# A change to a kernel

A Trainium2 kernel in raw Bass. Each change is traced through the code before it is run; then its result is given, and at the end why.

## The inputs

From the reference program:

~~~python
kernel_name = 'mk_lm_tower_d4_tok_ids768_r4_a88902'
~~~

The reference program's inputs, by name, type and shape:

~~~text
x: int32 [16, 128]
L0_tok_token_emb_table: float32 [119547, 192]
L0_tok_token_type_emb_table: float32 [2, 192]
L0_tok_full_position_emb_table: float32 [128, 192]
L0_attn_Wq: float32 [192, 192]
L0_attn_bq: float32 [192]
L0_attn_Wk: float32 [192, 192]
L0_attn_bk: float32 [192]
L0_attn_Wv: float32 [192, 192]
L0_attn_bv: float32 [192]
L0_ffn_router_w: float32 [16, 192]
L0_ffn_w1: float32 [192, 3072]
L0_ffn_w2: float32 [3072, 192]
L1_attn_norm_w: float32 [192]
L1_attn_norm_b: float32 [192]
L1_attn_in_w: float32 [768, 192]
L1_attn_conv_w: float32 [384, 4]
L1_attn_conv_b: float32 [384]
L1_attn_xproj_w: float32 [44, 384]
L1_attn_dt_w: float32 [384, 12]
L1_attn_dt_b: float32 [384]
L1_attn_A_log: float32 [384, 16]
L1_attn_D: float32 [384]
L1_attn_out_w: float32 [192, 384]
L1_ffn_Wr: float32 [8, 192]
L1_ffn_W1: float32 [8, 768, 192]
L1_ffn_b1: float32 [8, 768]
L1_ffn_W2: float32 [8, 192, 768]
L1_ffn_b2: float32 [8, 192]
L1_ffn_sW1: float32 [768, 192]
L1_ffn_sb1: float32 [768]
L1_ffn_sW2: float32 [192, 768]
L1_ffn_sb2: float32 [192]
L2_attn_w_qkv: float32 [576, 192]
L2_attn_b_qkv: float32 [576]
L2_attn_w_proj: float32 [192, 192]
L2_attn_b_proj: float32 [192]
L2_ffn_P: float32 [8, 192, 16]
L2_ffn_C: float32 [8, 64, 16]
L2_ffn_W1: float32 [8, 64, 16, 32]
L2_ffn_b1: float32 [8, 64, 32]
L2_ffn_W2: float32 [8, 64, 32, 16]
L2_ffn_b2: float32 [8, 64, 16]
L2_ffn_G1: float32 [128, 64]
L2_ffn_g1b: float32 [64]
L2_ffn_G2: float32 [64, 192]
L2_ffn_g2b: float32 [192]
L3_attn_w_qkv: float32 [192, 2304]
L3_attn_scale: float32 [12]
L3_attn_w_out: float32 [768, 192]
L3_attn_b_out: float32 [192]
L3_ffn_switch_w: float32 [192, 8]
L3_ffn_switch_b: float32 [8]
L3_ffn_w1: float32 [8, 192, 768]
L3_ffn_b1: float32 [8, 768]
L3_ffn_w2: float32 [8, 768, 192]
L3_ffn_b2: float32 [8, 192]
~~~

## The kernel

This version passes the check below. Parts that the changes do not touch are left out, as marked.

~~~python
from contextlib import ExitStack
import concourse.bass as bass
from concourse import mybir
F32 = mybir.dt.float32
BF16 = mybir.dt.bfloat16
I32 = mybir.dt.int32
I16 = mybir.dt.int16
BF16_ONE = 0x3F80
ALU = mybir.AluOpType
ACT = mybir.ActivationFunctionType
AX = mybir.AxisListType
P = 128
NB = 16
D = 192
DC = 96
# ... lines 16 to 18 left out
T = NB * P
LN_EPS = 1e-5
BIG = 3.0e38
RND = 1.5 * 2.0 ** 23
LN2_HI, LN2_LO = 0.693359375, -2.12194440e-4
class Chain:
    def __init__(self, eng, sem):
        self.eng, self.sem, self.base, self.n = eng, sem, 0, 0
    def round(self, i, per_round, before=0):
        assert self.n == before
        self.base, self.n = before + i * per_round, 0
        self.per_round = per_round
    def end_round(self, before=0):
        assert self.n == self.per_round, self.n
        self.n = before
    def after(self, rounds):
        self.base, self.n = rounds * self.per_round, 0
    def step(self, ins):
        self.n += 1
        ins.then_inc(self.sem, 1)
        self.eng.wait_ge(self.sem, self.base + self.n)
# ... lines 40 to 50 left out
    def sb(self, name, shape, dt=F32):
        return self.ctx.enter_context(self.nc.sbuf_tensor(f"{self.name}_{name}", shape, dt))
    def psum(self, name, shape, dt=F32):
        return self.ctx.enter_context(self.nc.psum_tensor(f"{self.name}_{name}", shape, dt))
    def sem(self, name):
        self.sems.append(self.nc.alloc_semaphore(f"{self.name}_{name}"))
        return self.sems[-1]
    def block(self):
        return self.ctx.enter_context(self.nc.Block())
def along(ap, axis, shape):
    return ap.unsqueeze(axis).to_broadcast(shape)
# ... lines 62 to 71 left out
        ids_in, consts_in, rows_in = s.sem("ids_in"), s.sem("consts_in"), s.sem("rows_in")
# ... lines 73 to 134 left out
        tot, runs = s.sb("tot", [P, NB]), s.sb("runs", [P, NB, D // 16])
# ... lines 136 to 139 left out
        rows = [s.sb(f"rows{i}", [P, GS, D]) for i in range(2)]
# ... lines 141 to 148 left out
        w_in, dve, var_ready, std_ready = s.sem("w_in"), s.sem("dve"), s.sem("var_ready"), s.sem("std_ready")
# ... lines 150 to 264 left out
def gate_stage(nc, m, a, name, E, top, tie, soft_first, bias=None, keep_probs=False, keep_rank=False):
# ... lines 266 to 271 left out
        whole, part, bits = s.sb("whole", [P, NB, E]), s.sb("part", [P, NB, E]), s.sb("bits", [P, NB, E], I32)
        work = s.sb("work", [P, 2, NB, E, E])
        tie_sb = s.sb("tie", [P, E, E])
        bias_sb = s.sb("bias", [P, E])
# ... lines 276 to 312 left out
def experts_stage(nc, m, a, name, tiles, func, w1, w2):
    E, NT = len(tiles), sum(tiles)
# ... lines 315 to 317 left out
        w1_sb = s.sb("w1", [DC, 2, NT, P])
# ... lines 319 to 323 left out
        w_in, xg_ready = s.sem("w_in"), s.sem("xg_ready")
# ... lines 325 to 390 left out
KX = DC + 1
W1_COLS, W2_COLS = 2 * F3 * P, (F3 + 1) * D
XRING, ORING = 6, 4
EARLY = 2
XW = D + 1
def grouped_stage(nc, m, a):
    with Stage(nc, "gr") as s:
        w1 = s.sb("w1", [KX, E3, W1_COLS])
# ... lines 399 to 406 left out
        later = s.sb("later", [P, P], BF16)
# ... lines 408 to 410 left out
        runs = s.sb("runs", [P, E3, NB])
# ... lines 412 to 416 left out
        total = s.sb("total", [P, E3], BF16)
        n_tiles, ends, starts = (s.sb(n, [P, E3]) for n in ("n_tiles", "ends", "starts"))
        slot = s.sb("slot", [P, E3, NB])
        mine = s.sb("mine", [P, NB, E3])
# ... lines 421 to 426 left out
        rows = [s.sb(f"rows{i}", [P, XW]) for i in range(XRING)]
        xs = [s.sb(f"xs{i}", [KX, 2, P]) for i in range(2)]
# ... lines 429 to 441 left out
        rows_in = [s.sem(f"rows_in{i}") for i in range(XRING)]
        stored = [s.sem(f"stored{i}") for i in range(ORING)]
        back = [s.sem(f"back{b}") for b in range(NB)]
        block = s.block()
        x_rows = m.slot_scratch.rearrange("(i p) d -> i p d", p=P)
        o_rows = m.home_scratch[0:2 * T].rearrange("(t p k) d -> t p k d", p=P, k=2)
        @block.sync
        def _(sp):
            for dst, src in ((later[:].bitcast(I16), "later"), (marks[:], "tile_marks"), (tiles[:], "tile_ids"),
                             (runs[:], "tile_runs"), (homes[:], "tile_homes")):
# ... lines 452 to 458 stand in the diff
                if i >= XRING:
                    sp.wait_ge(turned, i - XRING + 1)
                    sp.wait_ge(stored[(i - XRING) % ORING], 16 * ((i - XRING) // ORING + 1))
                sp.dma_start(rows[i % XRING][:], x_rows[i]).then_inc(rows_in[i % XRING], 16)
            sp.wait_ge(w2_ready, NT3)
            for i in range(ORING):
                sp.wait_ge(stored[i], 16 * len(range(i, NT3, ORING)))
# ... lines 466 to 468 left out
        def _(pool):
# ... lines 470 to 474 left out
            for x in xs:
                nc.gpsimd.memset(x[DC:KX], 1.0).then_inc(cleared, 1)
            pool.wait_ge(cleared, 2)
            for k in range(2):
# ... lines 479 to 481 left out
                for b in range(NB):
                    nc.gpsimd.indirect_dma_start(m.slot_scratch,
# ... lines 484 to 490 stand in the diff
                e = pool.value_load(expert_i[0:1, i:i + 1], min_val=0, max_val=E3 - 1)
# ... lines 492 to 495 left out
                nc.gpsimd.tensor_copy(w1c[i % 2].rearrange("k c f p -> k (c f p)"),
                                      w1[:, bass.ds(e, 1), :].rearrange("k a c -> k (a c)")).then_inc(w1_ready, 1)
# ... lines 498 to 683 left out
HG, HJ = 3, 4
def retention_stage(nc, m, a, scratch):
    with Stage(nc, "ret") as s:
# ... lines 687 to 694 left out
        xs = s.sb("xs", [DC, 2, P])
# ... lines 696 to 704 left out
        back = s.sb("back", [P, NB, D])
# ... lines 706 to 708 left out
        w_in, xs_ready, proj_ready = s.sem("w_in"), s.sem("xs_ready"), s.sem("proj_ready")
        qkv_ready, sc_ready, ret_ready = s.sem("qkv_ready"), s.sem("sc_ready"), s.sem("ret_ready")
        o_ready, rs_ready, mean_ready = s.sem("o_ready"), s.sem("rs_ready"), s.sem("mean_ready")
        rsq_ready, var_ready, eps_added = s.sem("rsq_ready"), s.sem("var_ready"), s.sem("eps_added")
        std_ready, normed, stored = s.sem("std_ready"), s.sem("normed"), s.sem("stored")
# ... lines 714 to 746 left out
            def scores(b):
                pe.wait_ge(qkv_ready, b + 1)
                pe.wait_ge(ret_ready, b)
                for g in range(HG):
                    for j in range(HJ):
                        at = slice(32 * j, 32 * j + HD0)
                        last = nc.tensor.matmul(sc[:, j, g * P:(g + 1) * P], k[at, g, :], q[at, g, :],
                                                start=True, stop=True)
                last.then_inc(sc_ready, 1)
            def outputs(b, par):
                pe.wait_ge(ret_ready, b + 1)
                pe.wait_ge(normed, b)
                for g in range(HG):
                    for j in range(HJ):
                        hd = slice((g * HJ + j) * HD0, (g * HJ + j + 1) * HD0)
                        last = nc.tensor.matmul(o_ps[:, hd], ret[:, j, g * P:(g + 1) * P],
                                                kv[par][:, D + hd.start:D + hd.stop], start=True, stop=True)
                last.then_inc(o_ready, 1)
                pe.wait_ge(rs_ready, b + 1)
                nc.tensor.matmul(o_ps[:, 256:256 + H0], mean_w[:], rs[:], start=True, stop=True)\
                    .then_inc(mean_ready, 1)
                pe.wait_ge(rsq_ready, b + 1)
                nc.tensor.matmul(o_ps[:, 288:288 + H0], mean_w[:], rsq[:], start=True, stop=True)\
                    .then_inc(var_ready, 1)
# ... lines 771 to 788 left out
        def _(v):
# ... lines 790 to 797 left out
            def sequence(b, par, more=True):
# ... lines 799 to 810 left out
                heads = [P, H0, HD0]
# ... lines 812 to 834 left out
SLOT_P, SLOT_T = 108, 3
SLOTS = SLOT_P * SLOT_T
E7, F7 = 8, 6
N_ABOVE = 3
def switch_stage(nc, m, a):
    with Stage(nc, "sw") as s:
        w1 = s.sb("w1", [DC, 2, E7 * F7, P])
        w2 = s.sb("w2", [P, E7 * F7, D])
        b1 = s.sb("b1", [P, E7 * F7])
# ... lines 844 to 855 stand in the diff
        start = s.sb("start", [P, NB])
        weight = s.sb("weight", [P, NB])
# ... lines 858 to 868 stand in the diff
        col_ps, cnt_ps = up[0], up[1]
        x_rows = m.switch_scratch[0:E7 * SLOTS].rearrange("(e p t) d -> e p (t d)", p=SLOT_P, t=SLOT_T)
        o_rows = m.out_scratch[0:E7 * SLOTS].rearrange("(e p t) d -> e p (t d)", p=SLOT_P, t=SLOT_T)
        (turned, copied, key_out, key_in, consts_in, zeroed, w_in, compared, counted, placed, scattered,
# ... lines 873 to 879 stand in the diff
        @block.sync
# ... lines 881 to 887 stand in the diff
            sp.dma_start(p_row[:], m.key_scratch.rearrange("b s -> (b s)").partition_broadcast(P))\
                .then_inc(key_in, 16)
            sp.dma_start(w1[:], a["L3_w1"]).then_inc(w_in, 16)
            sp.dma_start(b1[:], a["L3_b1"]).then_inc(w_in, 16)
# ... lines 892 to 906 stand in the diff
            pool.wait_ge(placed, 1)
            for b in range(NB):
                nc.gpsimd.indirect_dma_start(m.switch_scratch,
                                             bass.IndirectOffsetOnAxis(ap=slot_in[:, b:b + 1], axis=0),
                                             m.xn[:, b, :], None).then_inc(scattered, 16)
            pool.wait_ge(placed, 2)
            for i in range(2):
                pool.wait_ge(stored[i], 16 * E7 // 2)
# ... lines 915 to 919 left out
        def _(pe):
            nc.tensor.transpose(col_ps[0:NB, 0:P], m.prob_max[:], m.ident[:]).then_inc(turned, 1)
            pe.wait_ge(zeroed, 1)
            nc.tensor.matmul(cnt_ps[:, 0:NB * E7], m.ones[0:SLOT_P, :], zero[:], start=True, stop=False)
            for j in range(NB):
                pe.wait_ge(compared, j + 1)
                for t in range(NB):
                    last = nc.tensor.matmul(cnt_ps[:, t * E7:(t + 1) * E7], above[j % N_ABOVE][:, t * P:(t + 1) * P],
                                            route[:, j, :], start=False,
# ... lines 929 to 940 stand in the diff
                pe.wait_ge(kept_x, e + 1)
# ... lines 942 to 983 left out
        def _(v):
            c = Chain(v, dve)
            full, flat = [P, NB, E7], [P, NB, D]
            c.step(nc.vector.tensor_copy(route[:], m.chosen[:]))
            v.wait_ge(consts_in, 48)
            c.step(nc.vector.tensor_tensor(count[:], m.chosen[:], along(base[:], 1, full), ALU.mult))
            c.step(nc.vector.tensor_reduce(start[:], count[:], AX.X, ALU.add))
            v.wait_ge(key_in, 16)
            for j in range(NB):
# ... lines 993 to 1007 stand in the diff
            c.step(nc.vector.tensor_reduce(rank[:], count[:], AX.X, ALU.add))
            c.step(nc.vector.tensor_scalar(keep[:], rank[:], CAP - 0.5, None, ALU.is_lt))
# ... lines 1010 to 1014 left out
            c.step(nc.vector.tensor_tensor(start[:], start[:], keep[:], ALU.mult))
# ... lines 1016 to 1023 stand in the diff
                    v.wait_ge(up_ready, F7 * (e - 1))
                nc.vector.tensor_copy(xs[e % 2][:], tr[:, :, 0:SLOTS]).then_inc(kept_x, 1)
            def keep_o(e):
                v.wait_ge(dn_ready, e + 1)
                if e >= 2:
                    v.wait_ge(stored[e % 2], 16 * (e // 2))
# ... lines 1030 to 1043 left out
SS, SR, SM, SH, SG = 8, 16, 64, 32, 64
SK = 4
ET = P // SH
HT = SM // ET
# ... lines 1048 to 1056 left out
HOLD = 3
class Own:
    def __init__(self, eng, sem):
        self.eng, self.sem, self.n = eng, sem, 0
# ... lines 1061 to 1066 left out
    def step(self, ins):
        self.need(self.mark(ins))
# ... lines 1069 to 1072 left out
W_CUT = 512
# ... lines 1074 to 1103 left out
        total = s.sb("total", [P, GS * SS])
# ... lines 1105 to 1113 left out
        w1 = wt[1][:].rearrange("p n t -> p (n t)").bitcast(F32).rearrange("p (h f) -> p h f", h=2)
# ... lines 1115 to 1443 left out
            def add_out(g, i):
                n = tail_turn(g) + 1 + i
                v.wait_ge(misc_ready, n + 1)
                at = m.h[:, g * GS + 2 * i:g * GS + 2 * i + 2, :].rearrange("p t d -> p (t d)")
                nc.vector.tensor_tensor(at, at, misc[:, 0:2 * D], ALU.add).then_inc(misc_kept, 1)
# ... lines 1449 to 1525 left out
CP = 96
# ... lines 1527 to 1537 left out
def mamba_stage(nc, m, a):
    NIT = ROUNDS_M * DS
    with Stage(nc, "mam") as s:
# ... lines 1541 to 1690 left out
            def outputs(g, i):
                pe.wait_ge(finished, 2 * g + 2)
                for t in range(2):
                    at = (2 * i + t) * P
                    for j in range(2 * MC):
                        last = nc.tensor.matmul(misc[:, t * D:(t + 1) * D], ys[:, j // MC, j % MC, at:at + P],
                                                out_w[:, j % MC, :], start=(j == 0), stop=(j == 2 * MC - 1))
                last.then_inc(misc_ready, 1)
# ... lines 1699 to 1846 left out
        def _(v):
# ... lines 1848 to 1868 left out
            def add_out(g, i, n):
                v.wait_ge(misc_ready, n + 1)
                at = m.h[:, g * MS + 2 * i:g * MS + 2 * i + 2, :].rearrange("p t d -> p (t d)")
                nc.vector.scalar_tensor_tensor(at, misc[:, 0:2 * D], 0.5, at, ALU.mult, ALU.add)\
                    .then_inc(misc_kept, 1)
# ... lines 1874 to 1895 left out
def s_l1attn(nc, m, a):
    norm_stage(nc, m, a, "n2", want_xn=True)
    norm_stage(nc, m, a, "n2b", src=m.xn, affine=("M_norm_w", "M_norm_b"), add_src=True)
    mamba_stage(nc, m, a)
H3, HD3 = 12, 64
# ... lines 1901 to 1906 stand in the diff
        wq = s.sb("wq", [DC, 2, H3 * HD3])
        wk = s.sb("wk", [DC, 2, H3 * HD3])
# ... lines 1909 to 2002 stand in the diff
                pe.wait_ge(out_kept, b)
                for i in range(HP):
# ... lines 2005 to 2037 stand in the diff
                act.wait_ge(ot_ready, b + 1)
                nc.scalar.activation(ot[:].rearrange("p (n i) t -> p n (i t)", n=2), narrow[:, :, 0:BH * P],
                                     ACT.Copy).then_inc(ot_copied, 1)
# ... lines 2041 to 2091 stand in the diff
QEPS, QMAX = 1.1920929e-07, 127.0
# ... lines 2093 to 2124 left out
        w_in, x_maxed, x_shared, w_ready, wt_ready, dg_ready, row_ready, dve, wt_kept, row_kept = (
            s.sem(n) for n in ("w_in x_maxed x_shared w_ready wt_ready dg_ready row_ready dve wt_kept row_kept").split())
# ... lines 2127 to 2183 left out
        xt = [s.sb(f"xt{i}", [DC, 2, P], BF16) for i in range(2)]
# ... lines 2185 to 2195 left out
        summed = [s.sem(f"summed{i}") for i in range(2)]
# ... lines 2197 to 2265 left out
def quant_heads_stage(nc, m, a, z):
    NH, W = H0, HG * P
# ... lines 2268 to 2278 left out
        mx, esum, fac, cand, ok = (s.sb(n, [P, NH]) for n in ("mx", "esum", "fac", "cand", "ok"))
# ... lines 2280 to 2288 left out
        heads = [P, NH, P]
# ... lines 2290 to 2294 left out
            def scores(b):
                pe.wait_ge(taken, b + 1)
                pe.wait_ge(qkt_copied, b)
                for n in range(2):
                    for g in range(HG):
                        at = (n * HG + g) * P
                        last = nc.tensor.transpose(t_ps[:, at:at + P], qk8[:, n, g].rearrange("p j d -> p (j d)"),
                                                   m.bf_ident[:])
                last.then_inc(qkt_ready, 1)
                pe.wait_ge(qkt_copied, b + 1)
                pe.wait_ge(x_ready, b)
                for g in range(HG):
                    for j in range(HJ):
                        rows = slice(32 * j, 32 * j + HD0)
                        last = nc.tensor.matmul(sc[:, j, g * P:(g + 1) * P], qkt[rows, 0, g, :], qkt[rows, 1, g, :],
                                                start=True, stop=True)
                last.then_inc(sc_ready, 1)
# ... lines 2312 to 2336 left out
            def front(b):
                act.wait_ge(qkt_ready, b + 1)
                act.wait_ge(sc_ready, b)
                nc.scalar.activation(qkt[:].rearrange("p n g t -> p (n g t)"), t_ps[:, 0:2 * W], ACT.Copy)\
                    .then_inc(qkt_copied, 1)
            def back(b):
                act.wait_ge(smt_ready, b + 1)
                act.wait_ge(ctx_ready, b)
                nc.scalar.activation(smt[:].rearrange("p (n k) t -> p n (k t)", n=2), smt_ps[:, :, 0:6 * P], ACT.Copy)\
                    .then_inc(smt_copied, 1)
                act.wait_ge(ctx_ready, b + 1)
                nc.scalar.activation(z.ctx[:, bass.ds(b, 1), :].rearrange("p a d -> p (a d)"), ctx_ps[:, 0:D],
                                     ACT.Copy).then_inc(ctx_kept, 1)
# ... lines 2350 to 2428 left out
        out_row, inv_row, b_int = (s.sb(n, [P, D]) for n in ("out_row", "inv_row", "b_int"))
# ... lines 2430 to 2433 left out
        part = [s.sb(f"part{i}", [P, D]) for i in range(2)]
        t_ps = [s.psum(f"t_ps{i}", [P, 1024], BF16) for i in range(2)]
        acc = [s.psum(f"acc{i}", [P, 512]) for i in range(2)]
        w_in, maxed, shared, c8_ready, dve = (s.sem(n) for n in "w_in maxed shared c8_ready dve".split())
# ... lines 2438 to 2441 left out
        summed = [s.sem(f"summed{i}") for i in range(2)]
# ... lines 2443 to 2525 left out
def consts():
    import numpy as np
    i = np.arange(P)
    c = {
        "ident": np.eye(P, dtype=np.float32),
        "ones": np.ones((P, P), np.float32),
        "earlier": (i[:, None] < i[None, :]).astype(np.float32),
        "decay": (1.0 / (1.0 + np.abs(i[:, None] - i[None, :]).astype(np.float32))).astype(np.float32),
# ... lines 2534 to 2539 stand in the diff
    c["tile_homes"] = np.broadcast_to((2 * (i[:, None, None] + P * np.arange(NB)[None, None, :])
                                       + np.arange(2)[None, :, None]), (P, 2, NB)).astype(np.int32).copy()
# ... lines 2542 to 2547 left out
    for n in range(DS):
# ... lines 2549 to 2555 stand in the diff
            for q in range(4):
# ... lines 2557 to 2568 left out
def layout(x):
    import numpy as np
    def rows(v):
        return np.broadcast_to(v, (P,) + v.shape).copy()
    def turned(w):
        return w.reshape(2, DC, -1).transpose(1, 0, 2)
    def heads(w):
# ... lines 2576 to 2579 left out
    L = {"ids": x["x"].T, "table": x["L0_tok_token_emb_table"], "pos": x["L0_tok_full_position_emb_table"],
         "types": rows(x["L0_tok_token_type_emb_table"])}
# ... lines 2582 to 2592 left out
    w1 = np.zeros((KX, E3, 2, F3 * P), np.float32)
# ... lines 2594 to 2606 left out
def more_layout(x, L, np, rows, turned, heads, tiles):
# ... lines 2608 to 2618 left out
    w1 = np.zeros((SS, 2 * SR, SM * SH), np.float32)
# ... lines 2620 to 2644 left out
    for at in C_ROWS:
# ... lines 2646 to 2649 left out
    L["M_out"] = chans(x["L1_attn_out_w"].T)
    w = x["L3_attn_w_qkv"]
# ... lines 2652 to 2658 stand in the diff
def s_l3ffn(nc, m, a):
# ... lines 2660 to 2678 left out
def tower(nc, a, out, stages):
    m = Held()
    with Stage(nc, "held") as s:
        m.h = s.sb("h", [P, NB, D])
        m.xw = s.sb("xw", [P, NB, XW])
        m.xn = m.xw[:, :, 0:D]
        m.xt = s.sb("xt", [DC, 2, T])
        m.ident = s.sb("ident", [P, P])
        m.ones = s.sb("ones", [P, P])
        m.bf_ident = s.sb("bf_ident", [P, P], BF16)
        m.logits = s.sb("logits", [P, NB, 16])
# ... lines 2690 to 2694 left out
        m.slot_scratch = nc.dram_tensor("slot_scratch", [NT3 * P, XW], F32).ap()
        m.home_scratch = nc.dram_tensor("home_scratch", [2 * T + NT3 * P, D], F32).ap()
        m.switch_scratch = m.slot_scratch.rearrange("r d -> (r d)")[0:(E7 * SLOTS + T) * D]\
            .rearrange("(r d) -> r d", d=D)
        m.out_scratch = nc.dram_tensor("out_scratch", [E7 * SLOTS, D], F32).ap()
# ... lines 2700 to 2703 left out
            stored = st.sem("stored")
# ... lines 2705 to 2721 left out
~~~

## The check

Each version is built for the chip and then run in the instruction-level simulator with its race detector on. The run must end, and the outputs must be finite and agree with the reference within bounds. A version can fail by a data race, a semaphore race, a deadlock, NaN or inf, wrong values, a read of memory that it has not written, or a refusal by the build. The simulator fills memory that was never written with NaN and refuses most reads of bytes that still belong to an earlier tile.

## Change 1, to the kernel above

~~~diff
--- before.py
+++ after.py
@@ -452,7 +452,8 @@
                 sp.dma_start(dst, a[src]).then_inc(const_in, 16)
             for dst, src in ((sw1[:], "L1_sw1"), (sw2[:], "L1_sw2"), (sb1[:], "L1_sb1"), (sb2[:], "L1_sb2")):
                 sp.dma_start(dst, a[src]).then_inc(small_in, 16)
-            sp.dma_start(w1[:], a["L1_w1"]).then_inc(w1_in, 16)
+            sp.dma_start(w1[0:DC], a["L1_w1"][0:DC]).then_inc(w1_in, 16)
+            sp.dma_start(w1[DC:KX], a["L1_w1"][DC:KX]).then_inc(w1_in, 16)
             sp.dma_start(w2[:], a["L1_w2"]).then_inc(w2_in, 16)
             sp.wait_ge(scattered, 32 * NB)
             for i in range(NT3):
@@ -484,7 +485,7 @@
                                                  bass.IndirectOffsetOnAxis(ap=place_i[k][:, b:b + 1], axis=0),
                                                  m.xw[:, b, :], None).then_inc(scattered, 16)
             pool.wait_ge(tiles_known, 1)
-            pool.wait_ge(w1_in, 16)
+            pool.wait_ge(w1_in, 32)
             pool.wait_ge(w2_in, 16)
             pool.wait_ge(s_dn, GS)
             for i in range(NT3):
@@ -844,12 +845,12 @@
         b2 = s.sb("b2", [P, E7, D])
         base = s.sb("base", [P, E7])
         trash = s.sb("trash", [P, NB])
-        later = s.sb("later", [P, P], BF16)
+        later = s.sb("later", [P, P])
         p_col = s.sb("p_col", [NB, P])
         p_row = s.sb("p_row", [P, T])
         route = s.sb("route", [P, NB, E7], BF16)
-        above = [s.sb(f"above{i}", [P, T], BF16) for i in range(N_ABOVE)]
-        level = [s.sb(f"level{i}", [P, P], BF16) for i in range(2)]
+        wide = s.sb("wide", [P, NB * D])
+        above = [wide[:].bitcast(BF16)[:, i * T:(i + 1) * T] for i in range(N_ABOVE)]
         count = s.sb("count", [P, NB, E7])
         rank = s.sb("rank", [P, NB])
         keep = s.sb("keep", [P, NB])
@@ -858,11 +859,11 @@
         fall = s.sb("fall", [P, NB])
         slot_in, slot_out = s.sb("slot_in", [P, NB], I32), s.sb("slot_out", [P, NB], I32)
         zero = s.sb("zero", [SLOT_P, NB * E7])
-        rows = [s.sb(f"rows{i}", [SLOT_P, SLOT_T, D]) for i in range(3)]
+        rows = [s.sb(f"rows{e}", [SLOT_P, SLOT_T, D]) for e in range(E7)]
         xs = [s.sb(f"xs{i}", [DC, 2, SLOTS]) for i in range(2)]
         ht = [s.sb(f"ht{i}", [P, F7, SLOTS]) for i in range(2)]
         o = [s.sb(f"o{i}", [SLOT_P, SLOT_T, D]) for i in range(2)]
-        y = s.sb("y", [P, NB, D])
+        y = wide[:].rearrange("p (t d) -> p t d", d=D)
         up = [s.psum(f"up{i}", [P, 512]) for i in range(2)]
         tr = s.psum("tr", [DC, 2, 512])
         dn = [s.psum(f"dn{i}", [P, 4, 256]) for i in range(2)]
@@ -873,7 +874,7 @@
          turned_x, kept_x, up_ready, h_ready, dn_ready, o_ready, dve) = (s.sem(n) for n in (
              "turned copied key_out key_in consts_in zeroed w_in compared counted placed scattered "
              "turned_x kept_x up_ready h_ready dn_ready o_ready dve").split())
-        rows_in = [s.sem(f"rows_in{i}") for i in range(3)]
+        rows_in = [s.sem(f"rows_in{e}") for e in range(E7)]
         stored = [s.sem(f"stored{i}") for i in range(2)]
         y_in = [s.sem(f"y_in{b}") for b in range(NB)]
         block = s.block()
@@ -881,7 +882,7 @@
         def _(sp):
             sp.wait_ge(copied, 1)
             sp.dma_start(m.key_scratch, p_col[:]).then_inc(key_out, 16)
-            sp.dma_start(later[:].bitcast(I16), a["later"]).then_inc(consts_in, 16)
+            sp.dma_start(later[:], a["later_bit"]).then_inc(consts_in, 16)
             sp.dma_start(base[:], a["slot_base"]).then_inc(consts_in, 16)
             sp.dma_start(trash[:], a["slot_trash"]).then_inc(consts_in, 16)
             sp.wait_ge(key_out, 16)
@@ -892,15 +893,11 @@
             sp.dma_start(b2[:], a["L3_b2"]).then_inc(w_in, 16)
             sp.dma_start(w2[:], a["L3_w2"]).then_inc(w_in, 16)
             sp.wait_ge(scattered, 16 * NB)
-            for e in range(E7 + 2):
-                if e < E7:
-                    if e >= 3:
-                        sp.wait_ge(turned_x, e - 2)
-                    sp.dma_start(rows[e % 3][:].rearrange("p t d -> p (t d)"), x_rows[e]).then_inc(rows_in[e % 3], 16)
-                if e >= 2:
-                    sp.wait_ge(o_ready, e - 1)
-                    sp.dma_start(o_rows[e - 2], o[e % 2][:].rearrange("p t d -> p (t d)"))\
-                        .then_inc(stored[e % 2], 16)
+            for e in range(E7):
+                sp.dma_start(rows[e][:].rearrange("p t d -> p (t d)"), x_rows[e]).then_inc(rows_in[e], 16)
+            for e in range(E7):
+                sp.wait_ge(o_ready, e + 1)
+                sp.dma_start(o_rows[e], o[e % 2][:].rearrange("p t d -> p (t d)")).then_inc(stored[e % 2], 16)
         @block.gpsimd
         def _(pool):
             nc.gpsimd.memset(zero[:], 0.0).then_inc(zeroed, 1)
@@ -929,12 +926,12 @@
                                             stop=(j == NB - 1 and t == NB - 1))
                 last.then_inc(counted, 1)
             def turn(e):
-                pe.wait_ge(rows_in[e % 3], 16 * (e // 3 + 1))
+                pe.wait_ge(rows_in[e], 16)
                 pe.wait_ge(kept_x, e)
                 for t in range(SLOT_T):
                     for c in range(2):
                         last = nc.tensor.transpose(tr[:, c, t * SLOT_P:(t + 1) * SLOT_P],
-                                                   rows[e % 3][:, t, c * DC:(c + 1) * DC],
+                                                   rows[e][:, t, c * DC:(c + 1) * DC],
                                                    m.ident[0:SLOT_P, 0:SLOT_P])
                 last.then_inc(turned_x, 1)
             def up_products(e):
@@ -993,15 +990,12 @@
                 if j >= N_ABOVE:
                     v.wait_ge(counted, j - N_ABOVE + 1)
                 out, mine, at = above[j % N_ABOVE], m.prob_max[:, j:j + 1], j * P
-                c.step(nc.vector.scalar_tensor_tensor(level[j % 2][:], p_row[:, at:at + P], mine, later[:],
-                                                      ALU.is_equal, ALU.mult))
                 if j:
                     nc.vector.tensor_scalar(out[:, 0:at], p_row[:, 0:at], mine, None, ALU.is_lt)
                 if j < NB - 1:
                     nc.vector.tensor_scalar(out[:, at + P:T], p_row[:, at + P:T], mine, None, ALU.is_le)
-                c.step(nc.vector.scalar_tensor_tensor(out[:, at:at + P], p_row[:, at:at + P], mine, level[j % 2][:],
-                                                      ALU.is_lt, ALU.add))
-                v.sem_inc(compared, 1)
+                nc.vector.scalar_tensor_tensor(out[:, at:at + P], p_row[:, at:at + P], mine, later[:],
+                                               ALU.subtract, ALU.is_lt).then_inc(compared, 1)
             v.wait_ge(counted, NB)
             c.step(nc.vector.tensor_tensor(count[:].rearrange("p t e -> p (t e)"), cnt_ps[:, 0:NB * E7],
                                            m.chosen[:].rearrange("p t e -> p (t e)"), ALU.mult))
@@ -1016,8 +1010,8 @@
             nc.vector.tensor_copy(slot_out[:], start[:]).then_inc(placed, 1)
             c.step(nc.vector.tensor_tensor(weight[:], keep[:], m.prob_max[:], ALU.mult))
             c.step(nc.vector.tensor_tensor(fall[:], m.prob_max[:], weight[:], ALU.subtract))
-            c.step(nc.vector.tensor_tensor(y[:], m.xn[:], along(fall[:], 2, flat), ALU.mult))
-            c.step(nc.vector.tensor_tensor(m.h[:], m.h[:], y[:], ALU.add))
+            c.step(nc.vector.tensor_tensor(y, m.xn[:], along(fall[:], 2, flat), ALU.mult))
+            c.step(nc.vector.tensor_tensor(m.h[:], m.h[:], y, ALU.add))
             def keep_x(e):
                 v.wait_ge(turned_x, e + 1)
                 if e >= 2:
@@ -1901,6 +1895,9 @@
 HP = H3 // 2
 KEPT = int(P * 0.75)
 ROUNDS = (P - KEPT) // 8
+BIG_DIAG = 2.0 ** 100
+BAR = 1.0e30
+NRING = 3
 def attention_stage(nc, m, a):
     BH = 3
     with Stage(nc, "att") as s:
@@ -1909,94 +1906,103 @@
         wv = s.sb("wv", [DC, 2, H3 * HD3])
         wo = s.sb("wo", [P, HP, D])
         bo = s.sb("bo", [P, D])
-        scale = s.sb("scale", [P, H3])
-        diag = s.sb("diag", [P, P])
-        xs = s.sb("xs", [DC, 2, P])
+        scale = s.sb("scale", [P, HP])
+        diag = s.sb("diag", [P, BH, P])
         q = s.sb("q", [P, HP, P])
         k_sb = s.sb("k", [P, HP, P])
-        val = [s.sb(f"val{i}", [P, H3 * HD3]) for i in range(2)]
-        all_dots = [s.sb(f"dots{i}", [P, H3, P]) for i in range(2)]
+        val = [s.sb(f"val{i}", [P, H3 * HD3]) for i in range(NRING)]
+        neg = [s.sb(f"neg{i}", [P, H3, P]) for i in range(NRING)]
+        se = [s.sb(f"se{i}", [P, P]) for i in range(NRING)]
+        probs = [s.sb(f"probs{i}", [P, H3, P]) for i in range(2)]
+        down = [s.sb(f"down{i}", [P, H3]) for i in range(2)]
+        total = [s.sb(f"total{i}", [P, H3]) for i in range(2)]
+        part = [s.sb(f"part{i}", [P, H3]) for i in range(2)]
+        top = s.sb("top", [P, H3, 8])
         out_row = s.sb("out_row", [P, D])
-        neg = s.sb("neg", [P, H3, P])
-        probs = s.sb("probs", [P, H3, P])
-        top = s.sb("top", [P, H3, 8])
-        se = s.sb("se", [P, P])
-        mx = s.sb("mx", [P, H3])
-        total = s.sb("total", [P, H3])
         pt = s.sb("pt", [P, H3, P])
         ot = s.sb("ot", [P, HP, P])
         wide = s.psum("wide", [P, 4, 512])
         narrow = s.psum("narrow", [P, 2, 512])
         out_ps = s.psum("out_ps", [P, 512])
-        names = ("w_in bo_added xs_ready q_ready qk_copied v_ready v_copied sc_ready dots_ready raised exped "
-                 "probs_ready pt_ready pt_copied ot_ready ot_copied out_ready out_kept out_added dve").split()
-        (w_in, bo_added, xs_ready, q_ready, qk_copied, v_ready, v_copied, sc_ready, dots_ready, raised, exped,
-         probs_ready, pt_ready, pt_copied, ot_ready, ot_copied, out_ready, out_kept, out_added, dve) = (s.sem(n) for n in names)
+        se_ps = s.psum("se_ps", [P, 512])
+        names = ("w_in bo_added turned_sign q_ready qk_copied v_ready v_copied sc_ready dots_ready searched lifted exped "
+                 "parted probs_ready pt_ready pt_copied ot_ready ot_copied out_ready out_kept out_added dve").split()
+        (w_in, bo_added, turned_sign, q_ready, qk_copied, v_ready, v_copied, sc_ready, dots_ready, searched, lifted, exped,
+         parted, probs_ready, pt_ready, pt_copied, ot_ready, ot_copied, out_ready, out_kept, out_added, dve) = (
+             s.sem(n) for n in names)
         apart = s.sem("apart")
+        summed = s.sem("summed")
         block = s.block()
         heads = [P, H3, P]
         @block.sync
         def _(sp):
             for dst, src in ((wq, "A_wq"), (wk, "A_wk"), (wv, "A_wv"), (wo, "A_wo"), (bo, "A_bo"),
-                             (scale, "A_scale"), (diag, "diag")):
+                             (scale, "A_scale"), (diag, "A_diag")):
                 sp.dma_start(dst[:], a[src]).then_inc(w_in, 16)
         @block.gpsimd
         def _(pool):
-            def columns(b):
-                pool.wait_ge(v_ready, b)
-                nc.gpsimd.tensor_copy(xs[:], m.xt[:, :, bass.ds(b * P, P)]).then_inc(xs_ready, 1)
+            def logits(b):
+                pool.wait_ge(searched, b + 1)
+                if b >= 2:
+                    pool.wait_ge(pt_ready, b - 1)
+                x, cut = probs[b % 2][:], neg[b % NRING][:]
+                nc.gpsimd.tensor_tensor(x, along(se[b % NRING][:], 1, heads), cut, ALU.subtract).then_inc(summed, 1)
             def add_out(b):
                 pool.wait_ge(out_kept, b + 1)
-                at = m.h[:, bass.ds(b, 1), :].rearrange("p a d -> p (a d)")
-                nc.gpsimd.tensor_tensor(at, at, out_row[:], ALU.add).then_inc(out_added, 1)
-            columns(0)
+                nc.gpsimd.tensor_tensor(m.h[:, b, :], m.h[:, b, :], out_row[:], ALU.add).then_inc(out_added, 1)
             pool.wait_ge(bo_added, 1)
-            with pool.Fori(0, NB - 1) as b:
-                columns(b + 1)
-                add_out(b)
+            for b in range(NB):
+                logits(b)
+                if b:
+                    add_out(b - 1)
             add_out(NB - 1)
         @block.tensor
         def _(pe):
-            pe.wait_ge(w_in, 112)
-            def scores(b, first=False):
-                pe.wait_ge(xs_ready, b + 1)
-                if not first:
-                    pe.wait_ge(pt_copied, b - 1)
-                    pe.wait_ge(ot_copied, b - 1)
-                    pe.wait_ge(dots_ready, b)
+            def scores(b):
+                at = slice(b * P, (b + 1) * P)
+                if b >= 2:
+                    pe.wait_ge(pt_copied, b - 2)
+                    pe.wait_ge(ot_copied, b - 2)
+                pe.wait_ge(dots_ready, b)
                 for n, w in enumerate((wq, wk)):
                     for i in range(HP):
                         for c in range(2):
                             last = nc.tensor.matmul(wide[:, 2 * n + i // BH, (i % BH) * P:(i % BH + 1) * P],
-                                                    w[:, c, i * P:(i + 1) * P], xs[:, c, :],
+                                                    w[:, c, i * P:(i + 1) * P], m.xt[:, c, at],
                                                     start=(c == 0), stop=(c == 1))
                 last.then_inc(q_ready, 1)
+                pe.wait_ge(v_copied, b)
                 for n in range(2):
                     for c in range(2):
-                        last = nc.tensor.matmul(narrow[:, n, 0:BH * P], xs[:, c, :],
+                        last = nc.tensor.matmul(narrow[:, n, 0:BH * P], m.xt[:, c, at],
                                                 wv[:, c, n * BH * P:(n + 1) * BH * P], start=(c == 0), stop=(c == 1))
                 last.then_inc(v_ready, 1)
                 pe.wait_ge(qk_copied, b + 1)
+                for n in range(4):
+                    nc.tensor.matmul(wide[:, n, 0:BH * P], m.ident[:], diag[:].rearrange("p i t -> p (i t)"),
+                                     start=True, stop=False)
                 for i in range(HP):
                     for j in range(2):
                         rows = slice(HD3 * j, HD3 * (j + 1))
-                        last = nc.tensor.matmul(wide[:, 2 * j + i // BH, (i % BH) * P:(i % BH + 1) * P],
-                                                q[rows, i, :], k_sb[rows, i, :], start=True, stop=True)
+                        nc.tensor.matmul(wide[:, 2 * j + i // BH, (i % BH) * P:(i % BH + 1) * P],
+                                         q[rows, i, :], k_sb[rows, i, :], start=False, stop=(i % BH == BH - 1))
+                for i in range(HP):
+                    last = nc.tensor.matmul(se_ps[:, 0:P], q[:, i, :], k_sb[:, i, :], start=(i == 0), stop=(i == HP - 1))
                 last.then_inc(sc_ready, 1)
-            def outputs(b, k, last_b=False):
+            def outputs(b):
                 pe.wait_ge(probs_ready, b + 1)
-                pe.wait_ge(dots_ready, b + 1 if last_b else b + 2)
+                pe.wait_ge(dots_ready, min(b + 3, NB))
                 for n in range(H3):
-                    last = nc.tensor.transpose(wide[:, n // BH, (n % BH) * P:(n % BH + 1) * P], probs[:, n, :],
+                    last = nc.tensor.transpose(wide[:, n // BH, (n % BH) * P:(n % BH + 1) * P], probs[b % 2][:, n, :],
                                                m.ident[:])
                 last.then_inc(pt_ready, 1)
                 pe.wait_ge(pt_copied, b + 1)
-                pe.wait_ge(v_copied, b + 1)
+                pe.wait_ge(v_copied, min(b + 3, NB))
                 for i in range(HP):
                     for j in range(2):
                         h = 2 * i + j
                         last = nc.tensor.matmul(narrow[HD3 * j:HD3 * (j + 1), i // BH, (i % BH) * P:(i % BH + 1) * P],
-                                                val[k][:, h * HD3:(h + 1) * HD3], pt[:, j * HP + i, :],
+                                                val[b % NRING][:, h * HD3:(h + 1) * HD3], pt[:, j * HP + i, :],
                                                 start=True, stop=True)
                 last.then_inc(ot_ready, 1)
                 pe.wait_ge(ot_copied, b + 1)
@@ -2005,33 +2011,43 @@
                     last = nc.tensor.matmul(out_ps[:, 0:D], ot[:, i, :], wo[:, i, :], start=(i == 0),
                                             stop=(i == HP - 1))
                 last.then_inc(out_ready, 1)
-            scores(0, first=True)
-            with pe.Fori(0, NB // 2 - 1) as i:
-                for k in range(2):
-                    scores(2 * i + k + 1)
-                    outputs(2 * i + k, k)
-            scores(NB - 1)
-            outputs(NB - 2, 0)
-            outputs(NB - 1, 1, last_b=True)
+            pe.wait_ge(w_in, 112)
+            for b in range(2):
+                scores(b)
+            for b in range(NB):
+                if b + 2 < NB:
+                    scores(b + 2)
+                outputs(b)
         @block.scalar
         def _(act):
-            act.wait_ge(w_in, 112)
-            def front(b, k):
+            def front(b):
                 act.wait_ge(q_ready, b + 1)
-                nc.scalar.activation(q[:].rearrange("p (n i) t -> p n (i t)", n=2), wide[:, 0:2, 0:BH * P], ACT.Copy)
+                for i in range(HP):
+                    nc.scalar.activation(q[:, i, :], wide[:, i // BH, (i % BH) * P:(i % BH + 1) * P], ACT.Copy,
+                                         scale=scale[:, i:i + 1])
                 nc.scalar.activation(k_sb[:].rearrange("p (n i) t -> p n (i t)", n=2), wide[:, 2:4, 0:BH * P],
                                      ACT.Copy).then_inc(qk_copied, 1)
                 act.wait_ge(v_ready, b + 1)
-                nc.scalar.activation(val[k][:].rearrange("p (n t) -> p n t", n=2), narrow[:, :, 0:BH * P], ACT.Copy)\
-                    .then_inc(v_copied, 1)
+                nc.scalar.activation(val[b % NRING][:].rearrange("p (n t) -> p n t", n=2), narrow[:, :, 0:BH * P],
+                                     ACT.Copy).then_inc(v_copied, 1)
                 act.wait_ge(sc_ready, b + 1)
+                if b >= NRING:
+                    act.wait_ge(lifted, b - NRING + 1)
+                nc.scalar.activation(se[b % NRING][:], se_ps[:, 0:P], ACT.Copy, scale=-1.0 / H3)
+                nc.scalar.activation(neg[b % NRING][:].rearrange("p (n i) t -> p n (i t)", n=4), wide[:, :, 0:BH * P],
+                                     ACT.Copy).then_inc(dots_ready, 1)
+            def softmax(b):
+                x = probs[b % 2]
+                act.wait_ge(lifted, b + 1)
                 for n in range(H3):
-                    last = nc.scalar.activation(all_dots[k][:, n, :], wide[:, n // BH, (n % BH) * P:(n % BH + 1) * P],
-                                                ACT.Copy, scale=scale[:, n:n + 1])
-                last.then_inc(dots_ready, 1)
-            def back(b, k):
-                act.wait_ge(raised, b + 1)
-                nc.scalar.activation(probs[:], all_dots[k][:], ACT.Exp).then_inc(exped, 1)
+                    last = nc.scalar.activation(x[:, n, :], x[:, n, :], ACT.Exp, bias=down[b % 2][:, n:n + 1],
+                                                accum_out=total[b % 2][:, n:n + 1])
+                last.then_inc(exped, 1)
+                act.wait_ge(parted, b + 1)
+                for n in range(H3):
+                    last = nc.scalar.activation(x[:, n, :], x[:, n, :], ACT.Copy, scale=part[b % 2][:, n:n + 1])
+                last.then_inc(probs_ready, 1)
+            def back(b):
                 act.wait_ge(pt_ready, b + 1)
                 nc.scalar.activation(pt[:].rearrange("p (n i) t -> p n (i t)", n=4), wide[:, :, 0:BH * P], ACT.Copy)\
                     .then_inc(pt_copied, 1)
@@ -2041,51 +2057,54 @@
                 act.wait_ge(out_ready, b + 1)
                 act.wait_ge(out_added, b)
                 nc.scalar.activation(out_row[:], out_ps[:, 0:D], ACT.Copy).then_inc(out_kept, 1)
-            front(0, 0)
-            with act.Fori(0, NB // 2 - 1) as i:
-                for k in range(2):
-                    front(2 * i + k + 1, 1 - k)
-                    back(2 * i + k, k)
-            front(NB - 1, 1)
-            back(NB - 2, 0)
-            back(NB - 1, 1)
+            act.wait_ge(w_in, 112)
+            act.wait_ge(turned_sign, 1)
+            for b in range(2):
+                front(b)
+            for b in range(NB):
+                if b + 2 < NB:
+                    front(b + 2)
+                softmax(b)
+                back(b)
         @block.vector
         def _(v):
             c = Chain(v, dve)
+            def mask(b):
+                v.wait_ge(summed, b + 1)
+                x, low = probs[b % 2][:], down[b % 2][:]
+                c.step(nc.vector.scalar_tensor_tensor(x, neg[b % NRING][:], BAR, x, ALU.add, ALU.min))
+                c.step(nc.vector.tensor_reduce(low, x, AX.X, ALU.max))
+                nc.vector.tensor_scalar(low, low, -1.0, None, ALU.mult).then_inc(lifted, 1)
+            def invert(b):
+                v.wait_ge(exped, b + 1)
+                nc.vector.reciprocal(part[b % 2][:], total[b % 2][:]).then_inc(parted, 1)
             v.wait_ge(w_in, 112)
+            nc.vector.tensor_scalar(scale[:], scale[:], -1.0, None, ALU.mult).then_inc(turned_sign, 1)
             nc.vector.tensor_tensor(m.h[:], m.h[:], along(bo[:], 1, [P, NB, D]), ALU.add).then_inc(bo_added, 1)
-            v.wait_ge(bo_added, 1)
-            def sequence(b, dots):
-                c.round(b, 2 + 2 * ROUNDS + 6)
+            for b in range(NB):
                 v.wait_ge(dots_ready, b + 1)
-                c.step(nc.vector.tensor_reduce(se[:], dots[:].rearrange("p n t -> p t n"), AX.X, ALU.add))
-                c.step(nc.vector.scalar_tensor_tensor(neg[:], dots[:], -1.0, along(diag[:], 1, heads), ALU.mult,
-                                                      ALU.max))
+                if b:
+                    v.wait_ge(searched, b)
+                cut = neg[b % NRING]
                 for r in range(ROUNDS):
                     v.sem_inc(apart, 1)
                     for n in range(H3):
-                        last = nc.vector.max(top[:, n, :], neg[:, n, :])
+                        last = nc.vector.max(top[:, n, :], cut[:, n, :])
                     c.step(last)
+                    if b and r == ROUNDS - 1:
+                        invert(b - 1)
                     v.sem_inc(apart, 1)
                     for n in range(H3):
-                        rev = neg[:, n, ::-1]
+                        rev = cut[:, n, ::-1]
                         last = nc.vector.match_replace(rev, top[:, n, :], rev, -BIG)
-                    c.step(last)
-                c.step(nc.vector.scalar_tensor_tensor(dots[:], along(se[:], 1, heads), 1.0 / H3, dots[:], ALU.mult,
-                                                      ALU.add))
-                c.step(nc.vector.tensor_scalar(neg[:], neg[:], -0.99 * BIG, -0.5 * BIG, ALU.is_lt, ALU.mult))
-                c.step(nc.vector.tensor_tensor(dots[:], dots[:], neg[:], ALU.add))
-                c.step(nc.vector.tensor_reduce(mx[:], dots[:], AX.X, ALU.max))
-                nc.vector.tensor_tensor(dots[:], dots[:], along(mx[:], 2, heads), ALU.subtract).then_inc(raised, 1)
-                v.wait_ge(exped, b + 1)
-                c.step(nc.vector.tensor_reduce(total[:], probs[:], AX.X, ALU.add))
-                c.step(nc.vector.reciprocal(total[:], total[:]))
-                nc.vector.tensor_tensor(probs[:], probs[:], along(total[:], 2, heads), ALU.mult)\
-                    .then_inc(probs_ready, 1)
-                c.end_round()
-            with v.Fori(0, NB // 2) as i:
-                for k in range(2):
-                    sequence(2 * i + k, all_dots[k])
+                    if r < ROUNDS - 1:
+                        c.step(last)
+                        if b and r == 0:
+                            mask(b - 1)
+                    else:
+                        last.then_inc(searched, 1)
+            mask(NB - 1)
+            invert(NB - 1)
 def s_l3attn(nc, m, a):
     norm_stage(nc, m, a, "n6")
     attention_stage(nc, m, a)
@@ -2534,6 +2553,7 @@
         "mean_w": np.full((P, P), 1.0 / (P * HD0), np.float32),
     }
     c["later"] = (i[None, :] > i[:, None]).astype(np.int16) * BF16_ONE
+    c["later_bit"] = (i[None, :] > i[:, None]).astype(np.float32) * np.float32(2.0 ** -40)
     c["tile_marks"] = np.broadcast_to(np.arange(NB, dtype=np.float32) * P, (P, NB)).copy()
     c["tile_ids"] = np.arange(NT3, dtype=np.float32)[None]
     c["tile_runs"] = np.broadcast_to((np.arange(NB) > 0).astype(np.float32), (P, E3, NB)).copy()
@@ -2549,7 +2569,7 @@
         for at in C_ROWS:
             pick[at + n, n] = BF16_ONE
     c["M_pick"] = pick
-    c["diag"] = np.where(np.eye(P), BIG, -BIG).astype(np.float32)
+    c["A_diag"] = np.broadcast_to(np.eye(P, dtype=np.float32)[:, None, :] * np.float32(BIG_DIAG), (P, 3, P)).copy()
     for name, which in (("sel_z", 0), ("sel_w", 1)):
         sel = np.zeros((4, 2 * SR, 4, NPART, len(PAIRS), SR), np.int16)
         for n, pair in enumerate(PAIRS):
@@ -2652,7 +2672,7 @@
     n = H3 * HD3
     L["A_wq"], L["A_wk"], L["A_wv"] = (turned(w[:, k * n:(k + 1) * n]) for k in range(3))
     L["A_wo"], L["A_bo"] = tiles(x["L3_attn_w_out"]), rows(x["L3_attn_b_out"])
-    L["A_scale"] = rows(x["L3_attn_scale"].reshape(HP, 2).T.reshape(-1))
+    L["A_scale"] = np.repeat(x["L3_attn_scale"].reshape(HP, 2).T, HD3, 0)
     w = np.concatenate([x["L2_attn_w_qkv"], x["L2_attn_w_proj"]], 0)
     L["Q_w"] = w.reshape(WC, DC, D).transpose(1, 0, 2)
     L["Q_b"], L["Q_bp"] = rows(x["L2_attn_b_qkv"]), rows(x["L2_attn_b_proj"])
~~~

### Trace

**Step 1. Hunks in order.**
- grouped_stage: the `w1` load is split at partition 96; the pool wait becomes `w1_in` 32.
- switch_stage buffers: `later` fp32, `level` removed, `above` and `y` both views of `wide`, eight `rows` and eight `rows_in`.
- switch_stage loops: eight loads, then eight stores; `turn` reads `rows[e]`; the diagonal compare is one op that increments `compared`.
- attention buffers: `neg`, `se`, `val` in rings of 3; `probs`, `down`, `total`, `part` in rings of 2; PSUM `se_ps`; new semaphores `turned_sign`, `searched`, `lifted`, `parted`, `summed`.
- pool `logits`; PE `scores` with a `diag` seed and `se_ps`; ACT `front` and `softmax`; DVE `mask` and `invert`; loops unrolled.
- Constants `later_bit`, `A_diag`, `A_scale` [128, 6].

**Step 2. `w1_in`.** Two DMAs give 32, and the pool waits for 32. Other waiters on `w1_in`, if any, are in lines left out.

**Step 3. switch_stage space.** In bytes per partition: `w1` 49,152, `w2` 36,864, `b2` 6,144, `p_row` 8,192, `wide` 12,288, `rows` 8 × 2,304 = 18,432, `xs` 5,184, `ht` 15,552, `o` 4,608. Five more `rows` and the fp32 `later` add 11,520 + 256; the aliasing removes 12,288 and the dropped `level` 512, so the total shrinks. The three `above` views take 3 × 2,048 bf16 = 12,288 bytes, exactly `wide`.

**Step 4. Does `y` overwrite `above` under PE?** The write of `y` follows `v.wait_ge(counted, NB)`, raised by the last matmul. The Trainium skill, TensorE page, states that matmuls complete in program order, so all reads of `above` are over. The gathers on `y_in` are in lines left out. Each `rows[e]` is written once, so the removed `turned_x` wait guarded nothing that remains. Store `e` waits `o_ready >= e + 1`, and `keep_o` still waits `stored`. The tie rule `(p_row - mine) < 2^-40` counts less-than, and equal where later: two distinct fp32 probabilities near 1/8 or above differ by far more than 2^-40.

**Step 5. Attention space and PSUM.** `neg` 18,432, `val` 9,216, `probs` 12,288, weights 23,040 and the rest stay well under the limit. PSUM: 4 + 2 + 1 + 1 = 8 banks, all of them. Each bank of `wide` gets one `start=True` seed over 384 columns, then three `start=False` matmuls on disjoint columns whose bits the seed set. `se_ps` sums the 12 heads over 128 rows. With `q` scaled by `-scale`, `wide` holds `-dots + 2^100` on the diagonal and `se` holds `+mean(dots)`. The layout of `A_scale` gives partition `64j + d`, column `i`, head `2i + j`, matching `q`.

**Step 6. Progress, trip 0.** PE runs scores 0, 1, 2, then outputs(0), which waits `probs_ready >= 1`. ACT runs front 0, 1, 2, then softmax(0), which waits `lifted >= 1`. DVE searches block 0, giving `searched` 1; pool `logits(0)` gives `summed` 1; DVE in b = 1, r = 0 runs `mask(0)`, `lifted` 1; ACT gives `exped` 1; `invert(0)` at r = 3 gives `parted` 1. outputs(0) needs `dots_ready >= 3`, met by front(2). scores(3) waits `pt_copied >= 1`, `ot_copied >= 1`, from back(0), which stands before front(3). front(3) waits `lifted >= 1`. `logits(2)` waits `pt_ready >= 1`. At the end `mask(15)` and `invert(15)` follow the loop and outputs(15) waits `dots_ready >= 16`. No cycle appears.

**Step 7. Ring reuse.** front(3) overwrites `neg[0]` and `se[0]` after `lifted >= 1`, which follows `mask(0)` and `summed >= 1`. `val[0]` is overwritten after `v_ready >= 4`, later in PE order than the `ot` matmuls of outputs(0). `down[0]` is rewritten in `mask(2)` after `summed >= 3`, behind `pt_ready >= 1`, behind softmax(0). `top` is rewritten after `searched >= b` or after `c.step(last)`. Each reuse has its line.

**Step 8. `total` read by `invert`.** `exped` sits on the last Exp, and `invert` waits `exped >= b + 1`. The Trainium skill does not say whether that increment covers the accumulator write separately; the printed wait is on the producing instruction.

**Step 9. Range of `mask`.** `match_replace` writes `-BIG` = -3.0e38 into `neg` at the 32 removed places per row. `logits` computes `se - cut`, there about +3.0e38, finite. `mask` computes `min(neg + 1e30, x)`: at removed places `-3.0e38 + 1e30`, which rounds to about -3.0e38. At kept places `neg + 1e30` is about 1e30 and the minimum is the logit `se + dots`. The diagonal, 2^100 ≈ 1.27e30, is the largest entry of `neg` and goes in round 0. The old code scaled its mask to `-0.5 * BIG`; does the full value overflow? Exp takes `x + down`, with `down = -max` of modest size, so the argument stays near -3.0e38, inside fp32's 3.4e38, and Exp gives 0. No inf arises.

**Step 10. Row tiles in one bank.** The seeds use all 128 rows; the head matmuls with j = 0 (rows 0–63) go to banks 0 and 1, those with j = 1 to banks 2 and 3. The Trainium skill, PSUM page, forbids different row tiles of one tiling mode in one bank at once. Here each bank takes one 64-row tile only, and the full-array seed is another mode. A 128-row matmul occupies the row groups that the 64-row one needs.

**Step 11. PSUM readers against PE.** ACT reads `se_ps` and `wide` after `sc_ready >= b + 1`; `dots_ready` is on the second copy, ACT's queue being strict FIFO; PE rewrites both only after `dots_ready >= b + 1` in scores(b + 1). outputs(0) transposes into `wide` after `dots_ready >= 3`. The `v` matmuls wait `v_copied >= b` and `ot_copied >= b - 2`; scores(3) needs only back(0), and outputs(1) comes after it and waits `v_copied >= 4`. The `q` copies read banks 0–1 while PE writes `narrow`, different banks.

**Step 12. Same-engine neighbours.** In the compare loop `compared` is on the last of three DVE writes to disjoint columns, in FIFO order. In softmax the Copy reads `x` after `parted`, which follows `exped`. `c.step` counts from base 0 without rounds, valid for unrolled code. In `mask`, the negate follows a `c.step`. `add_out` reads `m.h` after `bo_added`. ACT reads `scale` after `turned_sign`. `pt` is rewritten after `pt_ready >= b + 1`, later than the previous `ot` matmuls.

**Step 13. Weighing.** No fault is certain on the printed lines. The riskiest new access is front's overwrite of `neg[b % NRING]` and `se[b % NRING]`, closed by `act.wait_ge(lifted, b - NRING + 1)`; next is `y` over `above`, closed by `v.wait_ge(counted, NB)`. Remaining risk lies in increments placed only on the last of several instructions and in lines left out. The forecast is a pass.

Verdict before the run: it passes the check (chance of passing: 66 in 100).

### Result

The version passed the check. It also gave the right result on a Trainium2 chip.

## Why change 1 passed

A near version was refused by the build:

~~~text
ValueError: I-20300: Engine Pool is invalid for TensorScalarPtr instruction. Must be DVE. A scalar_tensor_tensor runs only on the Vector engine (DVE), and the compiler refuses the program. Use nc.vector.scalar_tensor_tensor
  line 2110, in s_l3attn: attention_stage(nc, m, a)
  line 1948, in attention_stage: @block.gpsimd
  line 1966, in _: logits(b)
  line 1957, in logits: c.step(nc.gpsimd.scalar_tensor_tensor(x, cut, BAR, x, ALU.add, ALU.min))
~~~

From that version to this one (the hunks that bear on the fault; 12 others are left out):

~~~diff
--- before.py
+++ after.py
@@ -1938,5 +1932,5 @@
              s.sem(n) for n in names)
         apart = s.sem("apart")
-        pool_done = s.sem("pool_done")
+        summed = s.sem("summed")
         block = s.block()
         heads = [P, H3, P]
@@ -1948,5 +1942,4 @@
         @block.gpsimd
         def _(pool):
-            c = Chain(pool, pool_done)
             def logits(b):
                 pool.wait_ge(searched, b + 1)
@@ -1954,9 +1947,5 @@
                     pool.wait_ge(pt_ready, b - 1)
                 x, cut = probs[b % 2][:], neg[b % NRING][:]
-                c.step(nc.gpsimd.tensor_tensor(x, along(se[b % NRING][:], 1, heads), cut, ALU.subtract))
-                c.step(nc.gpsimd.scalar_tensor_tensor(x, cut, BAR, x, ALU.add, ALU.min))
-                c.step(nc.gpsimd.tensor_reduce(down[b % 2][:], x, AX.X, ALU.max))
-                c.step(nc.gpsimd.tensor_scalar(down[b % 2][:], down[b % 2][:], -1.0, None, ALU.mult))
-                pool.sem_inc(lifted, 1)
+                nc.gpsimd.tensor_tensor(x, along(se[b % NRING][:], 1, heads), cut, ALU.subtract).then_inc(summed, 1)
             def add_out(b):
                 pool.wait_ge(out_kept, b + 1)
@@ -2081,4 +2070,10 @@
         def _(v):
             c = Chain(v, dve)
+            def mask(b):
+                v.wait_ge(summed, b + 1)
+                x, low = probs[b % 2][:], down[b % 2][:]
+                c.step(nc.vector.scalar_tensor_tensor(x, neg[b % NRING][:], BAR, x, ALU.add, ALU.min))
+                c.step(nc.vector.tensor_reduce(low, x, AX.X, ALU.max))
+                nc.vector.tensor_scalar(low, low, -1.0, None, ALU.mult).then_inc(lifted, 1)
             def invert(b):
                 v.wait_ge(exped, b + 1)
@@ -2103,6 +2100,9 @@
                     if r < ROUNDS - 1:
                         c.step(last)
+                        if b and r == 0:
+                            mask(b - 1)
                     else:
                         last.then_inc(searched, 1)
+            mask(NB - 1)
             invert(NB - 1)
 def s_l3attn(nc, m, a):
~~~

The version holds because the masking chain is split over engines that may run each instruction. The near version kept the chain in the pool's `logits`, including `nc.gpsimd.scalar_tensor_tensor(x, cut, BAR, x, ALU.add, ALU.min)`, and the build refused it: "Engine Pool is invalid for TensorScalarPtr instruction. Must be DVE." The rule that `scalar_tensor_tensor` runs only on the Vector engine comes from the message. Whether the pool's `tensor_reduce` and `tensor_scalar` behind it would have built is not run.

Of that chain this version leaves only `nc.gpsimd.tensor_tensor(x, ..., cut, ALU.subtract)` on the pool, on SBUF operands, and issues `nc.vector.scalar_tensor_tensor(x, neg[b % NRING][:], BAR, x, ALU.add, ALU.min)` in `mask`.

The split creates a cross-engine hand-over of `probs[b % 2]`. It is closed by `.then_inc(summed, 1)` on the subtract and `v.wait_ge(summed, b + 1)` in `mask`. The last instruction of `mask` raises `lifted`, so `act.wait_ge(lifted, b + 1)` guards `down` and `probs`, and `act.wait_ge(lifted, b - NRING + 1)` keeps `front` off `neg` and `se` until both readers are done. `mask(b - 1)` for b = 1 to 15 plus `mask(NB - 1)` bring `lifted` to 16, which `softmax(15)` needs. A version without these waits is not run.

The trace in hindsight. The forecast was right. Steps 6 and 7 decided it, through `summed` and `lifted`. No step checked which engine may run `scalar_tensor_tensor`, the rule that refused the near version. Step 12 is false in "the last of three DVE writes": j = 0 and j = 15 have two, and the conclusion stands. Steps 2 and 4 rested on left-out lines (other `w1_in` waiters, the `y_in` gathers). Step 10 closed on a guess about a 128-row matmul blocking a 64-row one. The pass clears those and step 8's doubt on `total` for the checker; the chip run gave right values but proves no general ordering.

To carry over. When a change moves elementwise work between GpSimd and the Vector engine, check each instruction's engine first (`scalar_tensor_tensor` builds only on the Vector engine), then find the increment and wait for each buffer that now crosses engines.
